# A change to a kernel

A Trainium2 kernel in raw Bass. Each change is traced through the code before it is run; then its result is given, and at the end why.

## The inputs

From the reference program:

~~~python
kernel_name = 'mk_xattn_ffn_d1_seqx_r4_190d19'
~~~

The reference program's inputs, by name, type and shape:

~~~text
x: float32 [16, 256, 256]
ctx_1024: float32 [16, 256, 256]
L0_xattn_Wq: float32 [256, 16, 64]
L0_xattn_bq: float32 [16, 64]
L0_xattn_Wk: float32 [256, 16, 64]
L0_xattn_bk: float32 [16, 64]
L0_xattn_Wv: float32 [256, 16, 64]
L0_xattn_bv: float32 [16, 64]
L0_xattn_Wo: float32 [16, 64, 256]
L0_xattn_bo: float32 [256]
L0_ffn_wq: float32 [256, 256]
L0_ffn_bq: float32 [256]
L0_ffn_wk: float32 [256, 256]
L0_ffn_bk: float32 [256]
L0_ffn_wv: float32 [256, 256]
L0_ffn_bv: float32 [256]
L0_ffn_wo: float32 [256, 256]
L0_ffn_bo: float32 [256]
L0_ffn_ln1_g: float32 [256]
L0_ffn_ln1_b: float32 [256]
L0_ffn_ln2_g: float32 [256]
L0_ffn_ln2_b: float32 [256]
L0_ffn_wr: float32 [256, 8]
L0_ffn_w1: float32 [8, 256, 1024]
L0_ffn_b1: float32 [8, 1024]
L0_ffn_w2: float32 [8, 1024, 256]
L0_ffn_b2: float32 [8, 256]
~~~

## The kernel

This version passes the check below. Parts that the changes do not touch are left out, as marked.

~~~python
from contextlib import ExitStack
import concourse.bass as bass
from concourse import mybir
F32 = mybir.dt.float32
F32R = mybir.dt.float32r
BF16 = mybir.dt.bfloat16
I32 = mybir.dt.int32
U32 = mybir.dt.uint32
ALU = mybir.AluOpType
ACT = mybir.ActivationFunctionType
AX_X = mybir.AxisListType.X
P = 128
# ... lines 13 to 15 left out
def xattn_moe(nc, x, ctx, Wq, bq, Wk, bk, Wv, bv, Wo, bo, swq, sbq, swk, sbk, swv, sbv, swo, sbo,
              g1, b1n, g2, b2n, wr, w1, b1, w2, b2, out):
    B, S, D = x.shape
    _, H, HD = Wq.shape
    E, _, F = w1.shape
    T = B * S
    C = -(-T // 4)
    KD, TT = D // P, S // P
    HT = H * HD // P
    SD = D // H
    GX, GY = H // 2, H // 4
    FT = F // P
# ... lines 28 to 36 stand in the diff
    whole = ExitStack()
    with whole:
        def sem(name):
            return whole.enter_context(nc.semaphore(name))
        def psum(name):
            return whole.enter_context(nc.psum_tensor(name, [P, 512], F32))
        def keep(name, shape, dt=F32):
            return whole.enter_context(nc.sbuf_tensor(name, shape, dt))
# ... lines 45 to 47 left out
        Dn = [psum(f"dense{k}") for k in range(2)]
        ident = keep("ident", [P, P])
# ... lines 50 to 52 left out
        desc = keep("desc", [P, E])
        g2c, b2c = keep("g2c", [P, KD]), keep("b2c", [P, KD])
        part_a = ExitStack()
        def sa(name, shape, dt=F32):
            return part_a.enter_context(nc.sbuf_tensor(name, shape, dt))
        def pair(name, shape):
            return sa(name + "_hi", shape, F32R), sa(name + "_lo", shape, F32R)
        Wqs, Wks, Wvs = (pair(n, [P, KD, H * HD]) for n in ("Wq", "Wk", "Wv"))
        Wos = pair("Wo", [P, HT, D])
        swqs, swks, swvs, swos = (pair(n, [P, KD, D]) for n in ("swq", "swk", "swv", "swo"))
# ... lines 63 to 76 left out
        OY = sa("self_out_T", [P, 2, S])
        O2 = sa("O2", [P, TT, D])
        tf = sa("affine_T", [P, KD, S])
        xt, ct, tn, xb, z, zk, xk, n2 = (sa(n, [P, TT, D]) for n in
                                         ("xt", "ct", "tn", "xb", "z", "zk", "xk", "n2"))
        bo_r, sbo_r = sa("bo_r", [P, D]), sa("sbo_r", [P, D])
# ... lines 83 to 85 left out
        wrs = sa("wrs", [P, KD, E])
        NX = P // 2 + HT
        nm = sa("neg_max", [P, TT, NX])
        nmy = sa("self_neg_max", [P, TT, H])
# ... lines 90 to 95 stand in the diff
        rcx, rcy = sa("rcx", [P, TT * 2]), sa("rcy", [P, TT * 4])
        st = sa("ln_st", [P, TT, 6])
        zs, xs = ((st, sa(f"mv_{n}", [P, TT, 2]), rs) for n, rs in (("z_n1", rs_zn), ("x_n2", rs_xn)))
        stats = {"z": zs, "n1": zs, "x": xs, "n2": xs}
        R = sa("route", [P, TT, 16])
        mr = sa("masked_ranks", [P, TT, 2, E])
        eq, m1 = mr[:, 0, :, :], mr[:, 1, :, :]
        L2 = sa("L2", [P, TT, E])
        M = sa("masks", [P, TT, 2, E], BF16)
        slot, oob = L2[:, :, 0:2], L2[:, :, 2:4]
        slot_u = sa("slot_u", [P, TT, 2], U32)
        tok_i = sa("tok_i", [P, TT], I32)
        part_a.close()
        part_c = ExitStack()
        def sc(name, shape, dt=F32):
            return part_c.enter_context(nc.sbuf_tensor(name, shape, dt))
        w1s, w2s = sc("w1s", [P, KD, F]), sc("w2s", [P, FT, D])
        W1 = [(sc(f"W1h{k}", [P, KD, F], F32R), sc(f"W1l{k}", [P, KD, F], F32R)) for k in range(2)]
        W2 = [(sc(f"W2h{k}", [P, FT, D], F32R), sc(f"W2l{k}", [P, FT, D], F32R)) for k in range(2)]
        b1e = [sc(f"b1e{k}", [P, FT]) for k in range(2)]
        b2e = [sc(f"b2e{k}", [P, D]) for k in range(2)]
        Xg = [sc(f"Xg{k}", [P, 2, D]) for k in range(2)]
        XTf = sc("XTf", [P, KD, 256])
        XT = [(sc(f"XTh{k}", [P, KD, 256], F32R), sc(f"XTl{k}", [P, KD, 256], F32R)) for k in range(2)]
# ... lines 120 to 126 stand in the diff
        tabs, tabf = sc("tabs", [NI, 2, P], I32), sc("tabf", [NI, 2, P])
# ... lines 128 to 147 stand in the diff
        rs_link = {n: sem(f"rs_link_{n}") for n in ("x", "z", "n1", "n2")}
        bn_link = {n: sem(f"bn_link_{n}") for n in ("x", "z", "n1", "n2")}
        ln_done = {n: sem(f"ln_{n}") for n in ("x", "z", "n1", "n2")}
        dense_full, dense_hi, dense_free = ([sem(f"dense{k}_{n}") for k in range(2)] for n in ("full", "hi", "free"))
        scoresT_full, scoresT_exp = ([sem(f"scoresT{k}_{n}") for k in range(2)] for n in ("full", "exp"))
        scores_full, scores_free = ([sem(f"scores{k}_{n}") for k in range(2)] for n in ("full", "free"))
# ... lines 154 to 159 left out
        st_base, st_n2, st_r = sem("st_base"), sem("st_n2"), sem("st_r")
# ... lines 161 to 173 left out
        wo_stage = O[:, :, :].rearrange("p a b -> p (a b)").rearrange("p (t n) -> p t n", n=D)
        def by_row(w):
            return w.rearrange("(k p) n -> p k n", p=P)
        weight_parts = [
# ... lines 178 to 185 left out
            ((xk[:, :, :], by_row(swv)), split(xk[:, :, :], [m[:, :, :] for m in swvs])),
# ... lines 187 to 190 left out
        def first(b, n=1):
            return isinstance(b, int) and b < n
        def hold(eng, s, value):
            eng.wait_ge(s, value)
            if not isinstance(value, int):
                eng.nop(nofuse=True)
# ... lines 197 to 205 left out
        LOOP, LOOP_END = 4, B - 3
# ... lines 207 to 291 left out
        def pe_qk(pe, i, kind, n):
# ... lines 293 to 296 left out
            if n == 0:
                pe.wait_ge(*is_free("T0" if kind == "q" else "T1", i))
                if first(b):
                    pe.wait_ge(w_lo, 1 if kind == "q" else 2)
# ... lines 301 to 327 left out
        def pe_Y1(pe, i, t):
# ... lines 329 to 336 left out
            for q in range(TT):
                for s in range(2):
                    rows = slice(64 * s, 64 * s + 3 * SD)
# ... lines 340 to 381 left out
        def pe_Y2(pe, i, u):
# ... lines 383 to 390 left out
            for j in range(2):
                for s in range(2):
                    rows = slice(64 * s, 64 * s + 3 * SD + 1)
# ... lines 394 to 491 left out
        def pe_P3aT(pe, i):
# ... lines 493 to 497 left out
            pe_transpose_in(pe, O2, dense("P3aT")).then_inc(dense_full[dbank["P3aT"]], 1)
# ... lines 499 to 514 left out
        def pe_logits(pe, i):
# ... lines 516 to 519 left out
            for t in range(TT):
                for k in range(KD):
                    last = pe.matmul(dense("logits")[:, t * E:(t + 1) * E], tf[:, k, t * P:(t + 1) * P], wrs[:, k, :],
# ... lines 523 to 539 left out
        def pe_biases(pe):
# ... lines 541 to 543 left out
            for t in range(HT):
                pe.matmul(Op[1][:, 0:D], bvc[:, t:t + 1].to_broadcast([P, P]), wo_stage[:, t, :],
                          start=t == 0, stop=t == HT - 1)
            for t in range(KD):
                last = pe.matmul(Op[1][:, D:2 * D], sbvc[:, t:t + 1].to_broadcast([P, P]), n2[:, t, :],
                                 start=t == 0, stop=t == KD - 1)
            last.then_inc(bias_full, 1)
        cnt_full, idsT_full = sem("cnt_full"), sem("idsT_full")
        xt_hi, pool_link, vx_ones, pool_b2, ld_tab2 = (sem(n) for n in (
            "xt_hi", "pool_link", "vx_ones", "pool_b2", "ld_tab2"))
        ld_b1, ld_b2 = [sem(f"ld_b1_{k}") for k in range(2)], [sem(f"ld_b2_{k}") for k in range(2)]
        cx_full, m1_full, m2_full = sem("cx_full"), sem("m1_full"), sem("m2_full")
        xt_ready, relu_done, h_hi, h_ready, y_ready = (sem(n) for n in (
# ... lines 557 to 573 stand in the diff
            body(0)
            with eng.Fori(1, NG // 8 - 1) as j:
                body(j)
            body(NG // 8 - 1)
        def c_T(pe, j, k):
# ... lines 579 to 582 left out
            if not (first(j) and k == 0):
                pe.wait_ge(xtf_ready, g)
            for q in range(2):
                for d in range(KD):
                    last = pe.transpose(bank(TB)[:, d, q * P:(q + 1) * P], Xg[r][:, q, d * P:(d + 1) * P], ident[:, :])
            last.then_inc(cx_full, 1)
        def c_M1(pe, j, k):
# ... lines 590 to 593 left out
            for c in range(4):
                if not (first(j) and k == 0):
# ... lines 596 to 602 left out
        def c_M2(pe, j, k):
            g, e2, r = j * 8 + k, (k // 4) % 2, k % 2
            pe.wait_ge(h_ready, g * 4 + 4)
            if not (first(j) and k < 2):
                pe.wait_ge(y_ready, g - 1)
# ... lines 608 to 613 left out
        def _(pe):
# ... lines 615 to 732 left out
            iterations(pe, body)
            for k in range(2):
                pe.wait_ge(dense_free[k], D_USE[k].total())
# ... lines 736 to 742 stand in the diff
                    if k < 7 or not (isinstance(j, int) and j == NG // 8 - 1):
                        c_T(pe, j, k + 1) if k < 7 else c_T(pe, j + 1, 0)
                    c_M1(pe, j, k)
                    if k or not first(j):
                        c_M2(pe, j, k - 1)
            groups(pe, body_c)
            c_M2(pe, NG // 8 - 1, 7)
        @blk.scalar
        def _(act):
            def split_hi(tensors):
                for n in tensors:
                    act.wait_ge(ld_w[n], 16)
                    for src, h, _ in weight_parts[n][1]:
                        last = act.activation(h, src, ACT.Copy)
                    last.then_inc(w_hi, 1)
            def T(i, n):
                b, job = i + 1, f"T{n}"
# ... lines 760 to 763 left out
            def qk(i, kind, n):
                b, job = i + 1, f"{kind}{n}"
# ... lines 766 to 768 left out
                dst, bias = (QT, bqc) if kind == "q" else (KT, bkc)
# ... lines 770 to 791 left out
            def x_exp(i, p):
                if not has(i):
                    return
                for s in range(2):
                    act.wait_ge(scoresT_full[s], ST_USE.upto(f"X{p}", i))
                    wait_some(act, x2_av, i * H + 2 * p - 1 + s if not first(i) or p else 0)
# ... lines 798 to 806 left out
            def y_out_T(i, g):
# ... lines 808 to 814 left out
                act.activation(OY[:, g % 2, :], Op[1][:, 0:S], ACT.Copy).then_inc(oy_out, 1)
# ... lines 816 to 969 left out
            act.wait_ge(ids_ready, 1)
# ... lines 971 to 975 left out
            act.activation(bb[2][:, :], bb[2][:, :], ACT.Exp).then_inc(exb, 1)
# ... lines 977 to 985 left out
        def _(dve):
# ... lines 987 to 989 left out
            dve.tensor_tensor(pick_x[:, :], ident[:, 0:HT], ident[:, 64:64 + HT], ALU.add).then_inc(consts, 1)
# ... lines 991 to 996 left out
            def ln_stats(n, src, b):
                st, mv, _ = stats[n]
# ... lines 999 to 1005 left out
            def ln_apply(n, src, dst, b):
                _, mv, rs = stats[n]
# ... lines 1008 to 1080 left out
            def xnorm(i, g):
# ... lines 1082 to 1089 left out
                dve.tensor_tensor(O[:, :, g * 2 * HD:(g + 1) * 2 * HD].rearrange("p q (a c) -> p q a c", a=2),
                                  o[:, :, :, 0:HD], r.unsqueeze(3).to_broadcast([P, TT, 2, HD]),
                                  ALU.mult).then_inc(xo_norm, 1)
            def ynorm(i, g):
# ... lines 1094 to 1104 left out
                dve.tensor_tensor(O2[:, :, g * 4 * SD:(g + 1) * 4 * SD].rearrange("p q (a c) -> p q a c", a=4),
                                  o[:, :, :, 0:SD], r.unsqueeze(3).to_broadcast([P, TT, 4, SD]),
                                  ALU.mult).then_inc(dense_free[dbank[job]], 1)
# ... lines 1108 to 1151 left out
            def each(ap, n=TT):
                return ap.unsqueeze(1).to_broadcast([P, n, E])
            def over(ap, n=TT):
                return ap.unsqueeze(2).to_broadcast([P, n, E])
            def router(b, part):
# ... lines 1157 to 1159 left out
                L = R[:, :, 0:E]
                if part == 0:
                    dve.wait_ge(*is_full("logits", b + 3))
                    if not first(b):
                        dve.wait_ge(st_r, b * 16)
                    dve.tensor_copy(R[:, :, 0:E], dense("logits")[:, 0:TT * E].rearrange("p (t e) -> p t e", e=E))\
# ... lines 1166 to 1169 left out
                    link(dve.tensor_tensor(m1[:, :, :], eq[:, :, :], each(desc[:, :]), ALU.mult))
                elif part == 1:
                    link(dve.tensor_reduce(R[:, :, 10], m1[:, :, :], AX_X, ALU.max))
                    link(dve.tensor_tensor(m1[:, :, :], each(desc[:, :]), over(R[:, :, 10]), ALU.is_equal))
                    link(dve.scalar_tensor_tensor(L2[:, :, :], m1[:, :, :], -3.0e38, L, ALU.mult, ALU.add))
                elif part == 2:
                    link(dve.tensor_reduce(R[:, :, 13], L2[:, :, :], AX_X, ALU.max))
                    link(dve.tensor_tensor(eq[:, :, :], L2[:, :, :], over(R[:, :, 13]), ALU.is_equal))
                    link(dve.tensor_tensor(L2[:, :, :], eq[:, :, :], each(desc[:, :]), ALU.mult))
# ... lines 1179 to 1183 left out
            def ranks(b, part):
# ... lines 1185 to 1187 left out
                if part == 0:
                    dve.wait_ge(*is_full("ranks", b + 3))
                    dve.wait_ge(masks_ready, b + 1)
                    dve.tensor_tensor(mr[:, :, :, :], dense("ranks")[:, 0:32].rearrange("p (t a e) -> p t a e", t=TT, a=2),
                                      M[:, :, :, :], ALU.mult).then_inc(dense_free[dbank["ranks"]], 1)
                    link(dve.tensor_tensor(macc[:, :], macc[:, :], M[:, 0, :, :].rearrange("p a e -> p (a e)"),
                                           ALU.add))
                    dve.tensor_tensor(macc[:, :], macc[:, :], M[:, 1, :, :].rearrange("p a e -> p (a e)"), ALU.add)\
                       .then_inc(macc_ready, 1)
                    dve.wait_ge(*is_free("ranks", b + 3))
                    link(dve.tensor_reduce(R[:, :, 8:10], mr[:, :, :, :], AX_X, ALU.add))
                elif part == 1:
                    link(dve.tensor_scalar(slot[:, :, :], R[:, :, 10:12], -float(C), float(E * C), ALU.mult, ALU.add))
                    link(dve.tensor_tensor(slot[:, :, 0], slot[:, :, 0], R[:, :, 8], ALU.add))
                    link(dve.scalar_tensor_tensor(slot[:, :, 1], slot[:, :, 1], float(C - 1), R[:, :, 9],
                                                  ALU.add, ALU.subtract))
                else:
                    link(dve.tensor_scalar(oob[:, :, :], R[:, :, 8:10], float(C), FAR, ALU.is_ge, ALU.mult))
                    link(dve.tensor_tensor(slot[:, :, :], slot[:, :, :], oob[:, :, :], ALU.add))
                    if not first(b):
                        dve.wait_ge(scattered, b * 64)
                    link(dve.tensor_copy(tok_i[:, :], tok_f[:, :]))
                    link(dve.tensor_scalar(tok_f[:, :], tok_f[:, :], float(S), None, ALU.add))
# ... lines 1211 to 1213 left out
            lnx_apply(0)
            split_lo([0])
            T_lo(-1, 0)
# ... lines 1217 to 1222 stand in the diff
            qk_lo(-1, "q", 0)
            qk_lo(-1, "k", 0)
            lnx_apply(1)
# ... lines 1226 to 1240 left out
            def body(i):
                lnz_stats(i - 1)
                T_lo(i, 0)
                if first(i):
                    split_lo([3])
                    dve.wait_ge(bias_full, 1)
                    dve.tensor_tensor(bo_r[:, :], Op[1][:, 0:D], bo_r[:, :], ALU.add)
                    dve.tensor_tensor(sbo_r[:, :], Op[1][:, D:2 * D], sbo_r[:, :], ALU.add).then_inc(bias_ready, 1)
# ... lines 1249 to 1268 left out
                if first(i):
# ... lines 1270 to 1317 left out
            link(dve.tensor_copy(cnt[:, :], Dn[1][:, 0:16]))
            link(dve.tensor_copy(tabf[:, :, :], tabs[:, :, :]))
            link(dve.tensor_scalar(spos_i[:, :], spos_i[:, :], C - 1, None, ALU.bitwise_and))
            link(dve.tensor_copy(spos[:, :], spos_i[:, :]))
            link(dve.tensor_tensor(own_e[:, :], own_e[:, :], cnt[0:NI, 0:E], ALU.mult))
            link(dve.tensor_reduce(cnt_own[:, :], own_e[:, :], AX_X, ALU.add))
# ... lines 1324 to 1332 stand in the diff
                r1, r2, f1, f2, v1, v2 = (Rv[:, :, c] for c in range(8, 14))
                dve.tensor_tensor(ex[:, :, :], Rv[:, :, 0:E], over(v1, NT), ALU.subtract).then_inc(exb_in, 1)
                dve.tensor_tensor(bb[2][:, :], v2, v1, ALU.subtract).then_inc(exb_in, 1)
                dve.wait_ge(exb, 2)
                link(dve.tensor_reduce(bb[0][:, :], ex[:, :, :], AX_X, ALU.add))
                link(dve.reciprocal(bb[1][:, :], bb[0][:, :]))
                link(dve.tensor_tensor(bb[2][:, :], bb[2][:, :], bb[1][:, :], ALU.mult))
                link(dve.tensor_tensor(ex[:, :, :], each(desc[:, :], NT), over(f2, NT), ALU.is_equal))
                link(dve.tensor_tensor(ex[:, :, :], ex[:, :, :], each(cnt[:, 0:E], NT), ALU.mult))
                link(dve.tensor_reduce(bb[3][:, :], ex[:, :, :], AX_X, ALU.add))
                link(dve.tensor_tensor(bb[3][:, :], bb[3][:, :], r2, ALU.add))
                link(dve.scalar_tensor_tensor(bb[4][:, :], r1, float(C), bb[1][:, :], ALU.is_lt, ALU.mult))
                link(dve.scalar_tensor_tensor(bb[5][:, :], bb[3][:, :], float(C), bb[2][:, :], ALU.is_lt, ALU.mult))
# ... lines 1346 to 1359 stand in the diff
                dve.wait_ge(we_hi, e * 2 + 1)
                dve.tensor_tensor(W1[e2][1][:, :, :], w1s[:, :, :], f32(W1[e2][0][:, :, :]),
                                  ALU.subtract).then_inc(we_lo, 1)
                dve.wait_ge(we_hi, e * 2 + 2)
                dve.tensor_tensor(W2[e2][1][:, :, :], w2s[:, :, :], f32(W2[e2][0][:, :, :]),
                                  ALU.subtract).then_inc(we_lo, 1)
            def xt_split(j, k):
                g, r = j * 8 + k, k % 2
                dve.wait_ge(xtf_ready, g + 1)
                if not (first(j) and k < 2):
# ... lines 1370 to 1372 left out
                dve.tensor_tensor(XT[r][1][:, :, :], XTf[:, :, :], f32(XT[r][0][:, :, :]),
                                  ALU.subtract).then_inc(xt_ready, 1)
            def hid_lo(j, k):
                g = j * 8 + k
                for c in range(4):
                    dve.wait_ge(h_hi, g * 4 + c + 1)
                    o = slice(2 * c, 2 * c + 2)
                    dve.tensor_tensor(HT_[k % 2][1][:, o, :], hid[c % 2][:, :, :], f32(HT_[k % 2][0][:, o, :]),
                                      ALU.subtract).then_inc(h_ready, 1)
            def y_out(j, k):
# ... lines 1383 to 1393 stand in the diff
            def body_c(j):
                for k in range(8):
                    if k % 4 == 1 and not (k == 5 and isinstance(j, int) and j == NG // 8 - 1):
                        weights(j * 2 + k // 4 + 1, 1 - k // 4)
                    if k < 7 or not (isinstance(j, int) and j == NG // 8 - 1):
                        xt_split(j, k + 1) if k < 7 else xt_split(j + 1, 0)
                    hid_lo(j, k)
                    if k or not first(j):
# ... lines 1402 to 1418 stand in the diff
            def link(ins):
                n[0] += 1
                ins.then_inc(pool_link, 1)
                hold(pool, pool_link, n[0])
            link(pool.memset(ident[:, :], 0.0))
            link(pool.affine_select(out=ident[:, :], in_=ident[:, :], compare_op=ALU.not_equal, fill=1.0, base=0,
                                    pattern=[[-1, P]], channel_multiplier=1))
            pool.memset(neghalf[:, :], -0.5).then_inc(pool_consts, 1)
            pool.wait_ge(pool_consts, 1)
            def rsqrt(name, b):
                _, mv, rs = stats[name]
                hold(pool, mv_done[name], b + 1)
                pool.tensor_scalar(rs[:, :], mv[:, :, 1], EPS, None, ALU.add).then_inc(rs_link[name], 1)
                hold(pool, rs_link[name], b + 1)
                pool.tensor_tensor(rs[:, :], rs[:, :], neghalf[:, :], ALU.pow).then_inc(rs_done[name], 1)
            def both(ap):
                return ap[:, :].unsqueeze(1).to_broadcast([P, TT, D])
            rsqrt("x", 0)
            link(pool.memset(upper[:, :], 1.0))
            link(pool.affine_select(out=upper[:, :], in_=upper[:, :], compare_op=ALU.is_gt, fill=0.0, base=0,
                                    pattern=[[1, P]], channel_multiplier=-1))
# ... lines 1440 to 1442 left out
            few = nm[:, 0, 0:E].bitcast(I32)
            link(pool.iota(few, pattern=[[-1, E]], base=E, channel_multiplier=0))
            link(pool.tensor_copy(desc[:, :], few))
            link(pool.memset(nm[:, :, :], 0.0))
# ... lines 1447 to 1452 stand in the diff
            pool.wait_ge(w_lo, 2)
            pool.memset(Vx[:, :, :, HD:HD + 1], 1.0).then_inc(vx_ones, 1)
            pool.wait_ge(ld_small, 16 * SMALL)
            def scatter(b):
                if not has(b):
                    return
                hold(pool, slots_ready, b + 1)
                if first(b):
                    for s in zeroed:
                        hold(pool, s, 16)
                for t in range(TT):
                    for a in range(2):
                        pool.indirect_dma_start(slot_d[a], bass.IndirectOffsetOnAxis(slot_u[:, t, a:a + 1], 0),
                                                tok_i[:, t:t + 1], None, bounds_check=E * C - 1,
                                                oob_is_err=False).then_inc(scattered, 16)
            def xb_bias(b):
                if not has(b):
                    return
                hold(pool, ld_r, b * 16 + 16)
                if first(b):
                    hold(pool, bias_ready, 1)
                pool.tensor_tensor(xb[:, :, :], xb[:, :, :], both(bo_r), ALU.add).then_inc(xb_ready, 1)
            def base(b):
                if not has(b):
                    return
                hold(pool, is_free("P3am", b + 2)[0], is_free("P3am", b + 2)[1])
                hold(pool, xk_ready, b + 1)
                pool.tensor_tensor(xk[:, :, :], zk[:, :, :], xk[:, :, :], ALU.add).then_inc(base_ready, 1)
            def keep_copies(b):
                if not has(b):
                    return
                hold(pool, ln_done["z"], b + 1)
                if not first(b):
                    hold(pool, st_base, b * 16)
                pool.tensor_copy(xk[:, :, :], xb[:, :, :]).then_inc(xk_ready, 1)
                if not first(b):
                    hold(pool, ln_done["n2"], b)
                pool.tensor_tensor(zk[:, :, :], z[:, :, :], both(sbo_r), ALU.add).then_inc(zk_ready, 1)
            def body(i):
# ... lines 1492 to 1494 left out
                base(i - 2)
# ... lines 1496 to 1500 left out
            hold(pool, ld_tab, 16)
            pool.iota(spos_i[:, :], pattern=[[1, P]], base=0, channel_multiplier=P).then_inc(pool_b, 1)
            pool.memset(own_e[:, :], 1.0).then_inc(pool_b2, 1)
            hold(pool, pool_b2, 1)
            pool.affine_select(out=own_e[:, :], in_=own_e[:, :], compare_op=ALU.is_ge, fill=0.0, base=0,
                               pattern=[[-(C // P), E]], channel_multiplier=1).then_inc(pool_b2, 1)
# ... lines 1507 to 1543 stand in the diff
                sp.dma_start(dst, src, allow_slow_non_contiguous=True).then_inc(ld_small, 16)
                count[0] += 1
            count = [0]
            def rows(a, b):
                return a[b, :, :].rearrange("(t p) d -> p t d", p=P) if isinstance(b, int) else \
                    a[bass.ds(b, 1), :, :].rearrange("a (t p) d -> p (a t) d", p=P)
            def tokens(a, b):
                return rows(a.rearrange("(b s) d -> b s d", s=S), b)
            def load_x(b):
                sp.dma_start(xt[:, :, :], rows(x, b)).then_inc(ld_x, 16)
            def load_c(b):
                sp.dma_start(ct[:, :, :], rows(ctx, b)).then_inc(ld_c, 16)
            def load_r(b):
                sp.dma_start(xb[:, :, :], rows(x, b)).then_inc(ld_r, 16)
            load_x(0)
            load_c(0)
            def load_weights(tensors):
                for n in tensors:
                    if n == 3:
                        sp.wait_ge(w_lo, 1)
                    (dst, src), _ = weight_parts[n]
# ... lines 1565 to 1574 left out
            small(wrs[:, :, :], wr.rearrange("(k p) e -> p k e", p=P))
            assert count[0] == SMALL, count[0]
            load_weights([2])
# ... lines 1578 to 1586 stand in the diff
                    return
                sp.wait_ge(scores_free[0], S_USE[0].upto("negy", i))
                for s in range(2):
                    sp.dma_start(SQ[64 * s + 3 * SD:64 * s + 3 * SD + 1, :, :].bitcast(F32),
                                 my[s * HT:(s + 1) * HT, :]).then_inc(shift_placed, 16)
            def store_qk(i):
                if not has(i - 1):
                    return
                for n, (job, pt, order) in enumerate((("P2q", q_parts, (0, 1, 0)), ("P2k", k_parts, (0, 0, 1)))):
# ... lines 1596 to 1600 left out
            def place_qk(i, t):
# ... lines 1602 to 1607 left out
                for n, dst in enumerate((SQ, SK)):
# ... lines 1609 to 1613 left out
            def body(i):
# ... lines 1615 to 1621 left out
                if has(i - 3):
                    sp.wait_ge(slots_ready, i - 2)
                    sp.dma_start(route_d[i - 3] if isinstance(i, int) else
                                 route_d[bass.ds(i - 3, 1), :, :].rearrange("a p c -> (a p) c"),
# ... lines 1626 to 1632 stand in the diff
                if has(i - 2):
                    sp.wait_ge(ln_done["n2"], i - 1)
                    sp.dma_start(tokens(n2_d, i - 2), n2[:, :, :]).then_inc(st_n2, 16)
# ... lines 1636 to 1641 left out
            for s in (st_base, st_n2, st_r):
                sp.wait_ge(s, B * 16)
            sp.wait_ge(scattered, B * 64)
            sp.wait_ge(cnt_full, 1)
            for a in range(2):
                sp.dma_start(tabs[:, a, :], slot_d[a].rearrange("(n p) a -> n (p a)", p=P))\
# ... lines 1648 to 1650 left out
            def at(a, e, pattern):
                return a[bass.ds(e, 1)].rearrange(pattern, p=P) if not isinstance(e, int) else \
                    a[e:e + 1].rearrange(pattern, p=P)
            def load_expert(e, e2):
                if not first(e):
                    sp.wait_ge(we_lo, e * 2 - 1)
                sp.dma_start(w1s[:, :, :], at(w1, e, "a (k p) f -> p (a k) f")).then_inc(ld_w1, 16)
                if not first(e):
                    sp.wait_ge(we_lo, e * 2)
                sp.dma_start(w2s[:, :, :], at(w2, e, "a (f p) d -> p (a f) d")).then_inc(ld_w2, 16)
                if not first(e, 2):
                    sp.wait_ge(y_ready, (e - 1) * 4)
                sp.dma_start(b1e[e2][:, :], at(b1, e, "a (f p) -> p (a f)"), allow_slow_non_contiguous=True)\
                    .then_inc(ld_b1[e2], 16)
# ... lines 1665 to 1699 stand in the diff
        'L0_ffn_w1', 'L0_ffn_b1', 'L0_ffn_w2', 'L0_ffn_b2']
def kernel(**inputs):
    import numpy as np
# ... lines 1703 to 1705 left out
    arrays, args = {}, []
    for name in _INS:
        a = np.ascontiguousarray(inputs[name])
# ... lines 1709 to 1715 stand in the diff
~~~

## The check

Each version is built for the chip and then run in the instruction-level simulator with its race detector on. The run must end, and the outputs must be finite and agree with the reference within bounds. A version can fail by a data race, a semaphore race, a deadlock, NaN or inf, wrong values, a read of memory that it has not written, or a refusal by the build. The simulator fills memory that was never written with NaN and refuses most reads of bytes that still belong to an earlier tile.

## Change 1, to the kernel above

~~~diff
--- before.py
+++ after.py
@@ -28,9 +28,9 @@
     XS, YS = float(HD) ** -0.5, float(SD) ** -0.5
     KEEP = 0.8
     assert S == 256 and D == 256 and HD == 64 and SD == 16 and H == 16 and E == 8 and C == 1024
-    base_d = nc.dram_tensor("base_rows", (T, D), F32).ap()
+    SPARE = 256
     n2_d = nc.dram_tensor("n2_rows", (T, D), F32).ap()
-    y_d = nc.dram_tensor("y_rows", (E * C, D), F32).ap()
+    gates_d = nc.dram_tensor("gate_rows", (T * 2, 1), F32).ap()
     route_d = nc.dram_tensor("route_rows", (B, P, TT * 16), F32).ap()
     qk_d = [nc.dram_tensor(f"self_{n}_rows", (H, 3, SD, S), F32).ap() for n in "qk"]
     slot_d = [nc.dram_tensor(f"slot_tokens_{j}", (E * C, 1), I32).ap() for j in range(2)]
@@ -90,6 +90,7 @@
         bvc, sbvc = nmy[:, 0, 0:HT], nmy[:, 0, HT:HT + KD]
         mT = sa("neg_max_T", [P, S], F32R)
         my = OY[:, 1, :]
+        spare_ids = OY[:, 0, 0:E * C // P].bitcast(I32)
         pick_x = sa("pick_x", [P, HT], F32R)
         by_tile = sa("by_tile", [P, 4, TT])
         neghalf, tok_f, rs_zn, rs_xn = (by_tile[:, k, :] for k in range(4))
@@ -120,7 +121,8 @@
         hid = [sc(f"hid{k}", [P, 2, 256]) for k in range(2)]
         HT_ = [(sc(f"Hh{k}", [P, FT, 256], F32R), sc(f"Hl{k}", [P, FT, 256], F32R)) for k in range(2)]
         ys = [sc(f"ys{k}", [P, 2, D]) for k in range(2)]
-        gi = [sc(f"gi{k}", [P, 2], U32) for k in range(2)]
+        idx = [sc(f"idx{k}", [P, 2, 3], U32) for k in range(4)]
+        slot_gate = [sc(f"slot_gate{k}", [P, 2]) for k in range(4)]
         NT = T // P
         Ra = sc("route_all", [P, B, TT, 16])
         NI = E * C // P
@@ -128,20 +130,18 @@
         spos_i, spos = sc("spos_i", [NI, P], I32), sc("spos", [NI, P])
         own_e, cnt_own = sc("own_e", [NI, E]), sc("cnt_own", [NI, 1])
         cnt = sc("cnt", [P, 2 * E])
-        ids_u = sc("ids_u", [P, NI], U32)
+        ids_all = sc("ids_all", [P, NI, 3], U32)
+        ids_2 = sc("ids_2", [P, NI])
         ex = sc("ex", [P, NT, E])
-        bb = [sc(f"bb{k}", [P, NT]) for k in range(9)]
-        gidx = [sc(f"gidx{j}", [P, NT], U32) for j in range(2)]
-        gate = [sc(f"gate{j}", [P, NT]) for j in range(2)]
-        UD = 8
-        ya = [[sc(f"ya{j}_{k}", [P, UD, D]) for k in range(2)] for j in range(2)]
-        ba = [sc(f"ba{k}", [P, UD, D]) for k in range(2)]
+        bb = [sc(f"bb{k}", [P, NT]) for k in range(8)]
+        gate = sc("gate", [P, NT, 2])
         part_c.close()
         ld_w = [sem(f"ld_wt{k}") for k in range(8)]
         ld_small, ld_x, ld_c, ld_r = sem("ld_small"), sem("ld_x"), sem("ld_c"), sem("ld_r")
         w_hi, w_lo = sem("w_hi"), sem("w_lo")
         pool_consts, pool_rest, consts = sem("pool_consts"), sem("pool_rest"), sem("consts")
-        zeroed = [sem("table0_zeroed"), sem("table1_zeroed")]
+        zeroed = [sem("table0_zeroed"), sem("table1_spare")]
+        spare_zeroed, spare_ready = sem("spare_zeroed"), sem("spare_ready")
         bias_full, bias_ready = sem("bias_full"), sem("bias_ready")
         mv_done = {n: sem(f"mv_{n}") for n in ("x", "z", "n1", "n2")}
         rs_done = {n: sem(f"rs_{n}") for n in ("x", "z", "n1", "n2")}
@@ -557,17 +557,16 @@
             "xt_ready", "relu_done", "h_hi", "h_ready", "y_ready"))
         xtf_ready = sem("xtf_ready")
         gath = [[sem(f"gathered{k}_{q}") for q in range(2)] for k in range(2)]
-        gi_ready = sem("gi_ready")
+        idx_copied = sem("idx_copied")
+        gates_stored, y_sum = sem("gates_stored"), sem("y_sum")
+        gate_gathered = [[sem(f"gate_gathered{k}_{q}") for q in range(2)] for k in range(2)]
         ld_w1, ld_w2 = sem("ld_w1"), sem("ld_w2")
         we_hi, we_lo = sem("we_hi"), sem("we_lo")
-        st_y = [sem(f"st_y{k}") for k in range(2)]
+        y_added = [sem(f"y_added{k}") for k in range(2)]
         b_link, ids_sel, ids_ready, pool_b = sem("b_link"), sem("ids_sel"), sem("ids_ready"), sem("pool_b")
         ld_route, ld_tab = sem("ld_route"), sem("ld_tab")
         exb_in, exb = sem("exb_in"), sem("exb")
         gates_ready = sem("gates_ready")
-        rows_gathered = [sem(f"rows_gathered{k}") for k in range(UD)]
-        ld_base, st_out = [sem(f"ld_base{k}") for k in range(2)], [sem(f"st_out{k}") for k in range(2)]
-        comb_mid, comb = sem("comb_mid"), sem("comb")
         NG = E * C // 256
         TB, MB, YB = Sp[0], [Sp[1], Sn[0], Sn[1], Op[0]], [Op[1], Dn[0]]
         def groups(eng, body):
@@ -736,7 +735,8 @@
             pe.wait_ge(macc_ready, B + 1)
             pe.matmul(Dn[1][:, 0:16], ones_b[:, :], macc[:, :], start=True, stop=True).then_inc(cnt_full, 1)
             pe.wait_ge(ids_sel, 1)
-            pe.transpose(Dn[0][:, 0:NI], tabf[:, 0, :], ident[0:NI, 0:NI]).then_inc(idsT_full, 1)
+            pe.transpose(Dn[0][:, 0:NI], tabf[:, 0, :], ident[0:NI, 0:NI])
+            pe.transpose(Dn[0][:, NI:2 * NI], tabf[:, 1, :], ident[0:NI, 0:NI]).then_inc(idsT_full, 1)
             c_T(pe, 0, 0)
             def body_c(j):
                 for k in range(8):
@@ -1217,6 +1217,9 @@
             T_lo(-1, 1)
             split_lo([1])
             dve.wait_ge(ld_small, 16 * SMALL)
+            dve.wait_ge(pool_rest, 1)
+            dve.tensor_scalar(spare_ids, spare_ids, SPARE - 1, T, ALU.bitwise_and, ALU.bitwise_or)\
+               .then_inc(spare_ready, 1)
             for s in zeroed:
                 dve.wait_ge(s, 16)
             lnx_stats(1)
@@ -1324,9 +1327,13 @@
             link(dve.tensor_scalar(spos[:, :], spos[:, :], cnt_own[:, 0:1], None, ALU.is_lt))
             link(dve.tensor_tensor(tabf[:, 0, :], tabf[:, 0, :], tabf[:, 1, :], ALU.subtract))
             link(dve.tensor_tensor(tabf[:, 0, :], tabf[:, 0, :], spos[:, :], ALU.mult))
-            dve.tensor_tensor(tabf[:, 0, :], tabf[:, 0, :], tabf[:, 1, :], ALU.add).then_inc(ids_sel, 1)
+            link(dve.tensor_tensor(tabf[:, 0, :], tabf[:, 0, :], tabf[:, 1, :], ALU.add))
+            dve.tensor_scalar(tabf[:, 1, :], spos[:, :], -1.0, 1.0, ALU.mult, ALU.add).then_inc(ids_sel, 1)
             dve.wait_ge(idsT_full, 1)
-            dve.tensor_copy(ids_u[:, :], Dn[0][:, 0:NI]).then_inc(ids_ready, 1)
+            dve.tensor_scalar(ids_all[:, :, 0], Dn[0][:, 0:NI], float(T - 1), None, ALU.min)
+            link(dve.tensor_scalar(ids_2[:, :], Dn[0][:, 0:NI], float(T - 1), 2.0, ALU.min, ALU.mult))
+            dve.tensor_copy(ids_all[:, :, 2], Dn[0][:, 0:NI])
+            dve.tensor_tensor(ids_all[:, :, 1], ids_2[:, :], Dn[0][:, NI:2 * NI], ALU.add).then_inc(ids_ready, 1)
             def gates():
                 dve.wait_ge(ld_route, 16)
                 Rv = Ra[:, :, :, :].rearrange("p b t c -> p (b t) c")
@@ -1346,14 +1353,9 @@
                 link(dve.tensor_tensor(bb[6][:, :], bb[4][:, :], bb[5][:, :], ALU.add))
                 link(dve.tensor_scalar(bb[6][:, :], bb[6][:, :], FLT_EPS, None, ALU.max))
                 link(dve.reciprocal(bb[7][:, :], bb[6][:, :]))
-                link(dve.scalar_tensor_tensor(gate[0][:, :], bb[4][:, :], KEEP, bb[7][:, :], ALU.mult, ALU.mult))
-                link(dve.scalar_tensor_tensor(gate[1][:, :], bb[5][:, :], KEEP, bb[7][:, :], ALU.mult, ALU.mult))
-                link(dve.tensor_scalar(bb[8][:, :], r1, float(C - 1), float(E * C), ALU.min, ALU.add))
-                link(dve.scalar_tensor_tensor(bb[8][:, :], f1, -float(C), bb[8][:, :], ALU.mult, ALU.add))
-                link(dve.tensor_copy(gidx[0][:, :], bb[8][:, :]))
-                link(dve.tensor_scalar(bb[0][:, :], r2, float(C - 1), float(E * C + C - 1), ALU.min, ALU.subtract))
-                link(dve.scalar_tensor_tensor(bb[0][:, :], f2, float(C), bb[0][:, :], ALU.mult, ALU.add))
-                dve.tensor_scalar(gidx[1][:, :], bb[0][:, :], -1.0, None, ALU.mult).then_inc(gates_ready, 1)
+                dve.scalar_tensor_tensor(gate[:, :, 0], bb[4][:, :], KEEP, bb[7][:, :], ALU.mult, ALU.mult)
+                dve.scalar_tensor_tensor(gate[:, :, 1], bb[5][:, :], KEEP, bb[7][:, :], ALU.mult, ALU.mult)\
+                   .then_inc(gates_ready, 1)
                 link.per = link.n
                 link.done()
             def weights(e, e2):
@@ -1383,11 +1385,16 @@
                 g, r, e2 = j * 8 + k, k % 2, (k // 4) % 2
                 dve.wait_ge(m2_full, g + 1)
                 if not (first(j) and k < 2):
-                    dve.wait_ge(st_y[r], (j * 4 + (k - r) // 2) * 16)
+                    dve.wait_ge(y_added[r], (j * 4 + (k - r) // 2) * 32)
                 if k % 4 == 0:
                     dve.wait_ge(ld_b2[e2], (j + (k // 8)) * 16 + 16)
                 dve.tensor_tensor(ys[r][:, :, :], bank(YB[r]), b2e[e2][:, :].unsqueeze(1).to_broadcast([P, 2, D]),
-                                  ALU.add).then_inc(y_ready, 1)
+                                  ALU.add).then_inc(y_sum, 1)
+                dve.wait_ge(y_sum, g + 1)
+                for q in range(2):
+                    dve.wait_ge(gate_gathered[r][q], (j * 4 + (k - r) // 2) * 16 + 16)
+                    last = dve.tensor_scalar(ys[r][:, q, :], ys[r][:, q, :], slot_gate[k % 4][:, q:q + 1], None, ALU.mult)
+                last.then_inc(y_ready, 1)
             weights(0, 0)
             xt_split(0, 0)
             gates()
@@ -1402,17 +1409,6 @@
                         y_out(j, k - 1)
             groups(dve, body_c)
             y_out(NG // 8 - 1, 7)
-            for n in range(NT // UD):
-                dve.wait_ge(ld_base[n % 2], 16 * (n // 2 + 1))
-                for k in range(UD):
-                    dve.wait_ge(rows_gathered[k], 32 * (n + 1))
-                    c = n * UD + k
-                    for j in range(2):
-                        if j:
-                            dve.wait_ge(comb_mid, c + 1)
-                        dve.scalar_tensor_tensor(ba[n % 2][:, k, :], ya[j][n % 2][:, k, :], gate[j][:, c:c + 1],
-                                                 ba[n % 2][:, k, :], ALU.mult, ALU.add)\
-                           .then_inc((comb_mid, comb)[j], 1)
         @blk.gpsimd
         def _(pool):
             n = [0]
@@ -1447,6 +1443,8 @@
             link(pool.memset(mT[:, :].bitcast(F32), 0.0))
             link(pool.iota(tok_i[:, :], pattern=[[P, TT]], base=0, channel_multiplier=1))
             link(pool.tensor_copy(tok_f[:, :], tok_i[:, :]))
+            link(pool.memset(O2[:, :, :], 0.0))
+            link(pool.iota(spare_ids, pattern=[[1, E * C // P]], base=0, channel_multiplier=E * C // P))
             for s in range(2):
                 link(pool.memset(SK[64 * s + 32:64 * s + 64, :, :].bitcast(F32), 1.0))
             pool.memset(R[:, :, :], 0.0).then_inc(pool_rest, 1)
@@ -1507,37 +1505,52 @@
             hold(pool, pool_b2, 2)
             pool.affine_select(out=own_e[:, :], in_=own_e[:, :], compare_op=ALU.is_ge, fill=0.0, base=C // P - 1,
                                pattern=[[C // P, E]], channel_multiplier=-1).then_inc(pool_b, 2)
-            def gather(j, k):
+            def gather_x(j, k):
                 g, r = j * 8 + k, k % 2
                 if not (first(j) and k < 2):
                     hold(pool, cx_full, g - 1)
-                pool.tensor_copy(gi[r][:, :], ids_u[:, bass.ds(j * 16 + 2 * k, 2)]).then_inc(gi_ready, 1)
-                hold(pool, gi_ready, g + 1)
+                if not (first(j) and k < 4):
+                    hold(pool, y_added[r], (j * 4 + k // 2 - 1) * 32)
+                pool.tensor_copy(idx[k % 4][:, :, :], ids_all[:, bass.ds(j * 16 + 2 * k, 2), :]).then_inc(idx_copied, 1)
+                hold(pool, idx_copied, g + 1)
                 for q in range(2):
-                    pool.indirect_dma_start(Xg[r][:, q, :], None, n2_d, bass.IndirectOffsetOnAxis(gi[r][:, q:q + 1], 0),
+                    pool.indirect_dma_start(Xg[r][:, q, :], None, n2_d,
+                                            bass.IndirectOffsetOnAxis(idx[k % 4][:, q, 0:1], 0),
                                             bounds_check=T - 1, oob_is_err=False).then_inc(gath[r][q], 16)
+            def gather_gate(j, k):
+                for q in range(2):
+                    pool.indirect_dma_start(slot_gate[k % 4][:, q:q + 1], None, gates_d,
+                                            bass.IndirectOffsetOnAxis(idx[k % 4][:, q, 1:2], 0),
+                                            bounds_check=2 * T - 1, oob_is_err=False).then_inc(gate_gathered[k % 2][q], 16)
+            def add_y(j, k):
+                g, r = j * 8 + k, k % 2
+                hold(pool, y_ready, g + 1)
+                if not (first(j) and k == 0):
+                    hold(pool, y_added[1 - r], (j * 4 + (k + 1) // 2) * 32)
+                for q in range(2):
+                    pool.indirect_dma_start(out, bass.IndirectOffsetOnAxis(idx[k % 4][:, q, 2:3], 0), ys[r][:, q, :], None,
+                                            compute_op=ALU.add).then_inc(y_added[r], 16)
             hold(pool, ids_ready, 1)
-            gather(0, 0)
-            gather(0, 1)
+            gather_x(0, 0)
+            gather_x(0, 1)
+            hold(pool, gates_stored, 16)
+            hold(pool, spare_zeroed, 16)
+            hold(pool, st_base, B * 16)
             def body_c(j):
                 for k in range(8):
                     if k < 6:
-                        gather(j, k + 2)
+                        gather_x(j, k + 2)
                     elif not (isinstance(j, int) and j == NG // 8 - 1):
-                        gather(j + 1, k - 6)
+                        gather_x(j + 1, k - 6)
+                    gather_gate(j, k)
+                    if k:
+                        add_y(j, k - 1)
+                    elif not first(j):
+                        add_y(j - 1, 7)
             groups(pool, body_c)
-            for s in st_y:
-                hold(pool, s, NG // 2 * 16)
-            hold(pool, gates_ready, 1)
-            for n in range(NT // UD):
-                for k in range(UD):
-                    if n:
-                        pool.wait_ge(comb, (n - 1) * UD + k + 1)
-                    for j in range(2):
-                        pool.indirect_dma_start(ya[j][n % 2][:, k, :], None, y_d,
-                                                bass.IndirectOffsetOnAxis(gidx[j][:, n * UD + k:n * UD + k + 1], 0),
-                                                bounds_check=E * C - 1, oob_is_err=False)\
-                            .then_inc(rows_gathered[k], 16)
+            add_y(NG // 8 - 1, 7)
+            for k in range(2):
+                hold(pool, y_added[k], NG // 2 * 32)
         @blk.sync
         def _(sp):
             def small(dst, src):
@@ -1578,9 +1591,10 @@
             sp.wait_ge(ln_done["x"], 1)
             load_x(1)
             sp.wait_ge(pool_rest, 1)
-            for a in range(2):
-                sp.dma_start(slot_d[a].rearrange("(p c) a -> p (c a)", p=P),
-                             nm[:, 0, 0:E * C // P].bitcast(I32)).then_inc(zeroed[a], 16)
+            sp.wait_ge(spare_ready, 1)
+            for a, ids in enumerate((nm[:, 0, 0:E * C // P].bitcast(I32), spare_ids)):
+                sp.dma_start(slot_d[a].rearrange("(p c) a -> p (c a)", p=P), ids).then_inc(zeroed[a], 16)
+            sp.dma_start(out[T:T + SPARE, :].rearrange("(t p) d -> p t d", p=P), O2[:, :, :]).then_inc(spare_zeroed, 16)
             load_weights(range(3, 8))
             def place_shifts(i):
                 if not has(i - 2):
@@ -1626,7 +1640,7 @@
                                  R[:, :, :].rearrange("p t c -> p (t c)")).then_inc(st_r, 16)
                 if has(i - 2):
                     sp.wait_ge(base_ready, i - 1)
-                    sp.dma_start(tokens(base_d, i - 2), xk[:, :, :]).then_inc(st_base, 16)
+                    sp.dma_start(tokens(out[0:T, :], i - 2), xk[:, :, :]).then_inc(st_base, 16)
                 if has(i + 3):
                     sp.wait_ge(ln_done["x"], i + 3)
                     load_x(i + 3)
@@ -1665,35 +1679,18 @@
                 sp.dma_start(b2e[e2][:, :], (b2[e] if isinstance(e, int) else
                                              b2[bass.ds(e, 1), :].rearrange("a d -> (a d)")).partition_broadcast(P))\
                     .then_inc(ld_b2[e2], 16)
-            def store_y(j, k):
-                g, r = j * 8 + k, k % 2
-                sp.wait_ge(y_ready, g + 1)
-                yv = y_d.rearrange("(g q p) d -> g p q d", q=2, p=P)
-                sp.dma_start(yv[bass.ds(g, 1)].rearrange("a p q d -> p (a q) d") if not isinstance(g, int) else yv[g],
-                             ys[r][:, :, :]).then_inc(st_y[r], 16)
             load_expert(0, 0)
             load_expert(1, 1)
+            sp.wait_ge(gates_ready, 1)
+            sp.dma_start(gates_d.rearrange("(c p j) a -> p c (j a)", p=P, j=2), gate[:, :, :],
+                         allow_slow_non_contiguous=True).then_inc(gates_stored, 16)
             def body_c(j):
                 for k in range(8):
-                    store_y(j, k)
                     if k % 4 == 2 and not (isinstance(j, int) and j == NG // 8 - 1):
                         load_expert(j * 2 + 2 + k // 4, k // 4)
             groups(sp, body_c)
-            def tiles(a, n):
-                return a.rearrange("(i k p) d -> i p k d", k=UD, p=P)[n]
-            def load_base(n):
-                sp.dma_start(ba[n % 2][:, :, :], tiles(base_d, n)).then_inc(ld_base[n % 2], 16)
-            load_base(0)
-            load_base(1)
-            for n in range(NT // UD):
-                sp.wait_ge(comb, (n + 1) * UD)
-                sp.dma_start(tiles(out.rearrange("b s d -> (b s) d"), n), ba[n % 2][:, :, :])\
-                    .then_inc(st_out[n % 2], 16)
-                if n + 2 < NT // UD:
-                    sp.wait_ge(st_out[n % 2], 16 * (n // 2 + 1))
-                    load_base(n + 2)
             for k in range(2):
-                sp.wait_ge(st_out[k], 16 * (NT // UD // 2))
+                sp.wait_ge(y_added[k], NG // 2 * 32)
 _INS = ['x', 'ctx_1024', 'L0_xattn_Wq', 'L0_xattn_bq', 'L0_xattn_Wk', 'L0_xattn_bk', 'L0_xattn_Wv', 'L0_xattn_bv',
         'L0_xattn_Wo', 'L0_xattn_bo', 'L0_ffn_wq', 'L0_ffn_bq', 'L0_ffn_wk', 'L0_ffn_bk', 'L0_ffn_wv', 'L0_ffn_bv',
         'L0_ffn_wo', 'L0_ffn_bo', 'L0_ffn_ln1_g', 'L0_ffn_ln1_b', 'L0_ffn_ln2_g', 'L0_ffn_ln2_b', 'L0_ffn_wr',
@@ -1709,7 +1706,8 @@
         arrays[f"in_{name}"] = a
         args.append(nc.dram_tensor(f"in_{name}", a.shape, mybir.dt.from_np(a.dtype), kind="ExternalInput").ap())
     shape = arrays["in_x"].shape
-    out = nc.dram_tensor("out_rows", shape, F32, kind="ExternalOutput").ap()
+    rows = shape[0] * shape[1]
+    out = nc.dram_tensor("out_rows", (rows + 256, shape[2]), F32, kind="ExternalOutput").ap()
     xattn_moe(nc, *args, out)
     r = run_bass_kernel_spmd(nc, [arrays], core_ids=[0])
-    return r.results[0]["out_rows"]
+    return r.results[0]["out_rows"][:rows].reshape(shape)
~~~

### Trace

1. Hunks in order.
 - DRAM: `base_d` and `y_d` go, `gates_d` (T*2,1) comes, SPARE=256.
 - `spare_ids` is an I32 view of `OY[:, 0, 0:64]`.
 - SBUF: `gi`, `ids_u`, `gidx`, `ya`, `ba` go; `idx` x4, `slot_gate` x4, `ids_all`, `ids_2`, one `gate` come.
 - Semaphores: `zeroed[1]` renamed; `spare_zeroed`, `spare_ready`, `idx_copied`, `gates_stored`, `y_sum`, `gate_gathered`, `y_added` new.
 - PE: second transpose into `Dn[0][:, NI:2*NI]`.
 - DVE: `spare_ids` masking; `ids_all`; shorter `gates`; `y_out` scales by the gate; combine loop removed.
 - Pool: memset of `O2`, iota of `spare_ids`; `gather_x`, `gather_gate`, `add_y`.
 - SP: table fills, store of `O2` to `out[T:T+SPARE]`, base rows into `out`, gates store, final waits.
 - Host: `out` gets 256 more rows, sliced off.

2. Sizes: C=1024 and the `assert`s give T=4096, B=16, NI=64, NT=32, NG=32. SBUF of part c shrinks (`ya` and `ba` were 48 KiB per partition). `Dn[0]` uses 128 of 512 columns. Space closes.

3. Spare ids. Pool iota writes 64p+c, which is the slot number under `"(p c) a -> p (c a)"`. DVE waits `pool_rest` 1, applies `& 255`, `| 4096`, giving 4096..4351, and increments `spare_ready`. Both operations are bitwise, on a 32-bit integer, legal for VectorE. SP waits `spare_ready` and then fills the tables. No circular wait: SP passed `ln_done["x"]` 1 before, and DVE already had to await `zeroed`, which already stood behind `pool_rest`. `OY[:, 0, :]` is rewritten by ACT in `y_out_T`; the DMA read of it is covered on DVE by `for s in zeroed: dve.wait_ge(s, 16)`, after which the attention work that feeds ACT comes.

4. The third fill: `sp.dma_start(out[T:T + SPARE, :]..., O2[:, :, :]).then_inc(spare_zeroed, 16)`. It reads `O2`. Writer before: `link(pool.memset(O2[:, :, :], 0.0))`, completed before `pool_rest`, which SP awaits, so the value is ready. Next writer of `O2`: `ynorm`, `dve.tensor_tensor(O2[:, :, g * 4 * SD:...], ...)`. Question: what makes DVE wait until the DMA has read `O2`? The semaphore `spare_zeroed` is new, so no omitted unchanged line can name it; the printed uses are its creation, this increment, and `hold(pool, spare_zeroed, 16)` after `ids_ready`, i.e. in the second phase, after every `ynorm`. DVE's loop over `zeroed` covers the two table DMAs only.

5. Can another wait carry it? The table DMAs were issued before this one, so their completion says nothing of it. SP issues `load_weights(range(3, 8))` after it, and ACT waits on those `ld_w` counts. The Trainium skill's DMA page says completion is not FIFO per issuing engine, and names the completion semaphore as the ordering a kernel author has. It does say that within one queue of one engine, a later descriptor's completion means an earlier one has finished reading; a later load that covers all the same engines could therefore make the read over on silicon. That is an indirect argument about descriptors, and no semaphore edge states it. For `nm`, the passing code protects the same kind of read with an explicit wait on DVE. So the read of `O2` and the first `ynorm` write stand without a semaphore order. This is a write-after-read finding in SBUF.

6. Ids. `tabf[:, 1, :]` is overwritten with 1-spos after the linked select that reads it. PE transposes both after `ids_sel`. `ids_all[:, :, 0]`=min(id,4095), column 2 = id, column 1 = 2*min(id,4095)+choice. `ids_2` is linked before its reader. Each instruction has at most one PSUM tensor input. `ids_ready` is on the last of an in-order queue. All three columns are written before Pool copies them.

7. Gates. `gate[:, :, j]` goes to row c*256+2p+j, i.e. 2*token+j, matching column 1. SP waits `gates_ready`; Pool holds `gates_stored` before the first `gather_gate`. `load_expert(1, 1)` before it needs `we_lo` 1 and 2, given by `weights(0, 0)`, which DVE runs before `gates()`. No cycle.

8. Group loop. Pool trip g: gather_x(g+2), gather_gate(g), add_y(g-1).
 - g=2: gather_x of group 4 holds `y_added[0]` 32, group 0, added in trip 1.
 - j=1,k=0 (group 8): (4+0-1)*32=96, groups 0, 2, 4; all issued by trip 6. `idx[0]` is then free.
 - add_y(1) holds `y_added[0]` 32; add_y(2) holds `y_added[1]` (3//2)*32=32. Each group waits for the one before.
 - Last: add_y(31), then both parities to 16*32=512, matching SP's wait.
 DVE `y_out(g)` waits `gate_gathered[r][q]` 16*(g//2+1); gather_gate(g+2) is issued after add_y(g), hence after that wait, so counts do not mix. `ys` is rewritten only after `y_added[r]`. PE's bank waits keep using `y_ready`, one increment per group, now later than the bank read.

9. Do the two `add_y` DMAs of one group collide in `out`? A group lies in one expert, and a token chooses two distinct experts, so real rows are distinct; spare rows are slot&255, distinct over 256 consecutive slots. Base rows precede through `hold(pool, st_base, B * 16)`, and the zero rows through `spare_zeroed`. The accumulate is on GpSimd, where the skill puts it. Values close: unused slots add only to discarded rows.

10. Weighing: schedule, values, indices and operands close. What stays open is the `O2` read by the spare-row DMA against the first `ynorm` write, with no wait on `spare_zeroed` between. A detector that goes by semaphores is expected to report it in the first phase, before anything later matters; the remaining doubt is whether it credits queue order to that read. Forecast: a data race on `O2`.

Verdict before the run: it fails with a data race (chance of passing: 35 in 100).

### Result

The version passed the check.

## Why change 1 passed

A near version failed with a data race:

~~~text
RaceCondition: Single-core race (core 0)
READ(out_rows) without proper synchronization with prior op WRITE(out_rows) that updates y_added1 to 400, but this READ only waited on y_added1 >= 384. Both are SDMA packets (numbered per (queue, engine) ring, over the whole run, in the order their producers registered them): prior is packet #226 on SWDGE queue 0 (qPoolDynamic) engine 8; current is packet #227 on SWDGE queue 0 (qPoolDynamic) engine 8: same ring (engine 8), but no packet from #226 up to (not including) #227 carries DMB, and a bit on the later packet itself orders nothing before it. Remedy: DMB on the earlier packet (or one betw [cut]
[cut]
~~~

From that version to this one:

~~~diff
--- before.py
+++ after.py
@@ -29,5 +29,5 @@
     KEEP = 0.8
     assert S == 256 and D == 256 and HD == 64 and SD == 16 and H == 16 and E == 8 and C == 1024
-    SPARE = 128
+    SPARE = 256
     n2_d = nc.dram_tensor("n2_rows", (T, D), F32).ap()
     gates_d = nc.dram_tensor("gate_rows", (T * 2, 1), F32).ap()
@@ -1595,5 +1595,5 @@
             for a, ids in enumerate((nm[:, 0, 0:E * C // P].bitcast(I32), spare_ids)):
                 sp.dma_start(slot_d[a].rearrange("(p c) a -> p (c a)", p=P), ids).then_inc(zeroed[a], 16)
-            sp.dma_start(out[T:T + SPARE, :], O2[0:SPARE, 0, :]).then_inc(spare_zeroed, 16)
+            sp.dma_start(out[T:T + SPARE, :].rearrange("(t p) d -> p t d", p=P), O2[:, :, :]).then_inc(spare_zeroed, 16)
             load_weights(range(3, 8))
             def place_shifts(i):
@@ -1708,5 +1708,5 @@
     shape = arrays["in_x"].shape
     rows = shape[0] * shape[1]
-    out = nc.dram_tensor("out_rows", (rows + 128, shape[2]), F32, kind="ExternalOutput").ap()
+    out = nc.dram_tensor("out_rows", (rows + 256, shape[2]), F32, kind="ExternalOutput").ap()
     xattn_moe(nc, *args, out)
     r = run_bass_kernel_spmd(nc, [arrays], core_ids=[0])
~~~

The two scatter-adds of one group are the weak place. `add_y` holds the preceding group through `y_added[1 - r]`, but nothing waits between its q=0 and q=1 DMAs, so a group's rows must be distinct. The rule comes from the message and the DMA page: an accumulating DMA reads its destination, and one ring orders no earlier write before that read.

`SPARE = 256` keeps them distinct. An unused slot gets `(slot & 255) | 4096`, and a group is 256 consecutive slots. Real tokens do not repeat, because 1024 slots per expert make four whole groups and a token's two experts differ.

With 128, slots s and s+128 of one group share a spare row. The message fits: `y_added1` at 384 is 12 × 32, twelve odd groups finished, and 400 is the next odd group's (group 25) first DMA. Its second DMA had waited only for 384, the wait of `add_y(24)`. The colliding rows are likely spare ones; the message names only `out_rows`. The other two hunks size the zero fill and `out` to match. Spare rows are sliced off by `[:rows]`, so harm to returned values on a chip is doubtful; not run.

The trace in hindsight. The forecast was wrong. Step 5 went wrong. It quoted the DMA page's rule that a later descriptor's completion on one queue and engine means the earlier one has finished reading, then dismissed it because no semaphore edge states it. That rule covers this write-after-read.

`load_weights(range(3, 8))` follows the `O2` store on the same SP queue. The store and the weight tiles span 128 partitions, so each uses all 16 engines. ACT waits `ld_w[n]`, and DVE runs `split_lo([3])` in the first `body`, with the self-attention that feeds `ynorm` also behind later SP loads. This chain likely protects `O2`; no run isolates it, but the pass contradicts the step's claim of a reported race. The chain rests on read completion, which differs from the near version's write followed by a read.

Step 9 closed the decisive place correctly, with the right reason. The other recounted numbers, the 96 and 512 counts among them, stand.

To carry over. When scatter-add DMAs run without a wait between them, check that every index is distinct across the pair, padding rows included. For a DMA source overwritten later, ask whether later descriptors on the same queue and engines have completed, which ends the earlier read.
